# A change to a kernel

A Trainium2 kernel in Tile. Each change is traced through the code before it is run; then its result is given, and at the end why.

## The inputs

From the reference program:

~~~python
kernel_name = 'mk_gnn_preln_d2_gnn_r8_4c0f3e'
~~~

The reference program's inputs, by name, type and shape:

~~~text
x: float32 [12500, 160]
src: int32 [212500]
dst: int32 [212500]
edge_attr_16: float32 [212500, 16]
edge_attr_3: float32 [212500, 3]
edge_attr_4: float32 [212500, 4]
edge_attr_64: float32 [212500, 64]
node_vec1: float32 [12500, 1]
L0_gnn_Wfc1: float32 [16, 64]
L0_gnn_Wfc2: float32 [64, 192]
L0_gnn_Wsc0: float32 [64, 64]
L0_gnn_Wsc1: float32 [32, 32]
L0_gnn_Wl1_0: float32 [64, 64]
L0_gnn_Wl1_1: float32 [32, 32]
L0_gnn_Wl2_s: float32 [96, 64]
L0_gnn_Wl2_v: float32 [96, 32]
L0_gnn_Wa: float32 [96, 1]
L1_gnn_W_skip0: float32 [64, 96]
L1_gnn_W_skip1: float32 [32, 32]
L1_gnn_W_nl0: float32 [64, 64]
L1_gnn_W_nl1: float32 [32, 32]
L1_gnn_W_fc1: float32 [64, 64]
L1_gnn_W_fc2: float32 [64, 224]
L1_gnn_W_out_s: float32 [96, 96]
L1_gnn_W_out_v: float32 [128, 32]
~~~

## The kernel

This version passes the check below.

~~~python
import math
from contextlib import ExitStack
import concourse.bass as bass
import concourse.tile as tile
from concourse import mybir
from concourse.masks import make_identity
from concourse._compat import with_exitstack
F32 = mybir.dt.float32
BF16 = mybir.dt.bfloat16
I32 = mybir.dt.int32
AF = mybir.ActivationFunctionType
ALU = mybir.AluOpType
AX = mybir.AxisListType
PSUM = bass.MemoryType.PSUM
DRAM = bass.MemoryType.DRAM
P = 128
N = 12500
D = 160
S0, V1 = 64, 32
NB = 98
NP = P * NB
CB = 7
NCB = NB // CB
E = 212500
T = 1668
EP = T * P
PAD = N + 12
S = 3
NG = T // S
W = 32
HB = 160
HC = HB + 1
NQ = NG // 2
CQ = 2
G = 4
NQ1 = T // G
CT = 12
NCH = T // CT
CE = CT * P
CW = CT // S
K = 4
TR = NP
NT = NP + P
C0 = 385
C1 = 480
GV = 9
@with_exitstack
def gnn_kernel(ctx: ExitStack, tc: tile.TileContext, a, out):
    nc = tc.nc
    tt = nc.vector.tensor_tensor
    dram = ctx.enter_context(tc.tile_pool(name="dram", bufs=1, space=DRAM))
    const = ctx.enter_context(tc.tile_pool(name="const", bufs=1))
    fast = ctx.enter_context(ExitStack())
    res = fast.enter_context(tc.tile_pool(name="res", bufs=1))
    xr = res.tile([P, NB, D], F32, name="xr")
    xin = a["x"].rearrange("(p b) d -> p b d", b=NB)
    for c in range(NCB):
        nc.sync.dma_start(xr[:, c * CB:(c + 1) * CB, :], xin[:, c * CB:(c + 1) * CB, :])
    na = res.tile([P, NB], F32, name="na")
    nc.sync.dma_start(na, a["node_vec1"].rearrange("(p b) o -> p (b o)", b=NB))
    idx = {"src": res.tile([P, T], I32, name="idx_src")}
    nc.sync.dma_start(idx["src"], a["src_col"])
    where = res.tile([P, T], I32, name="where")
    fi = res.tile([P, NG], I32, name="fi")
    nc.sync.dma_start(fi, a["dst_ends"][0:1, :].to_broadcast([P, NG]))
    nw = res.tile([P, NCH], I32, name="nw")
    for k in range(CW):
        nc.sync.dma_start(nw[k * W:(k + 1) * W, :], a["win_first"][k:k + 1, :].to_broadcast([W, NCH]))
    ident = const.tile([P, P], F32, name="ident")
    make_identity(nc, ident)
    jp = const.tile([P, P], I32, name="jp")
    nc.gpsimd.iota(jp, pattern=[[1, P]], base=0, channel_multiplier=-1)
    before = const.tile([P, P], F32, name="before")
    nc.vector.tensor_scalar(before, jp, 0.0, None, op0=ALU.is_lt)
    tri = const.tile([P, 1], I32, name="tri")
    nc.gpsimd.iota(tri, pattern=[[1, 1]], base=TR, channel_multiplier=1)
    trash = const.tile([P, 1], F32, name="trash")
    nc.vector.tensor_copy(trash, tri)
    zero = const.tile([P, 4 * HC], F32, name="zero")
    nc.vector.memset(zero, 0.0)
    one = const.tile([P, 1], F32, name="one")
    nc.vector.memset(one, 1.0)
    oneb = const.tile([P, 1], BF16, name="oneb")
    nc.vector.memset(oneb, 1.0)
    wi = const.tile([P, W], I32, name="wi")
    nc.gpsimd.iota(wi, pattern=[[1, W]], base=0, channel_multiplier=0)
    inw = const.tile([P, W], F32, name="inw")
    nc.vector.tensor_copy(inw, wi)
    nf = res.tile([P, NCH], F32, name="nf")
    with tc.tile_pool(name="pm", bufs=1) as wk:
        pm = wk.tile([P, 1], I32, name="pm")
        nc.gpsimd.iota(pm, pattern=[[1, 1]], base=0, channel_multiplier=1)
        nc.vector.tensor_scalar(pm, pm, W - 1, None, op0=ALU.bitwise_and)
        tt(nf, nw, pm.to_broadcast([P, NCH]), ALU.add)
    def load(shape, src, name):
        t = const.tile(shape, F32, name=name)
        nc.scalar.dma_start(t, src)
        return t
    def scaled(t, s):
        nc.vector.tensor_scalar(t, t, s, None, op0=ALU.mult)
        return t
    w0_1 = const.tile([32, P], F32, name="w0_1")
    nc.vector.memset(w0_1, 0.0)
    w0_2 = const.tile([P, 192], F32, name="w0_2")
    for i in range(2):
        nc.scalar.dma_start(w0_1[i * 16:(i + 1) * 16, i * 64:(i + 1) * 64], a["L0_gnn_Wfc1"])
        for to, of, n in ((0, 64, 64), (64, 160, 32), (96, 0, 64), (160, 128, 32)):
            nc.scalar.dma_start(w0_2[i * 64:(i + 1) * 64, to:to + n], a["L0_gnn_Wfc2"][:, of:of + n])
    scaled(w0_1, 1.0 / 4.0)
    scaled(w0_2, 1.0 / 8.0)
    n0_s = const.tile([64, 2, 64], F32, name="n0_s")
    n0_v = const.tile([96, 2, 96], F32, name="n0_v")
    nc.vector.memset(n0_v, 0.0)
    for i, (s, v) in enumerate((("L0_gnn_Wl1_0", "L0_gnn_Wl1_1"), ("L0_gnn_Wsc0", "L0_gnn_Wsc1"))):
        nc.scalar.dma_start(n0_s[:, i, :], a[s])
        for m in range(3):
            nc.scalar.dma_start(n0_v[m * V1:(m + 1) * V1, i, m * V1:(m + 1) * V1], a[v])
    scaled(n0_s, 1.0 / 8.0)
    scaled(n0_v, 1.0 / math.sqrt(V1))
    o0_s = const.tile([96, 65], F32, name="o0_s")
    nc.scalar.dma_start(o0_s[:, 0:64], a["L0_gnn_Wl2_s"])
    nc.scalar.dma_start(o0_s[:, 64:65], a["L0_gnn_Wa"])
    scaled(o0_s[64:96], 1.0 / math.sqrt(3.0))
    o0_v = load([96, 32], a["L0_gnn_Wl2_v"], "o0_v")
    w1_1 = const.tile([P, P], F32, name="w1_1")
    nc.vector.memset(w1_1, 0.0)
    w1_2 = const.tile([P, 224], F32, name="w1_2")
    for i in range(2):
        nc.scalar.dma_start(w1_1[i * 64:(i + 1) * 64, i * 64:(i + 1) * 64], a["L1_gnn_W_fc1"])
        for to, of, n in ((0, 64, 64), (64, 0, 64), (128, 128, 32), (160, 192, 32), (192, 160, 32)):
            nc.scalar.dma_start(w1_2[i * 64:(i + 1) * 64, to:to + n], a["L1_gnn_W_fc2"][:, of:of + n])
    n1_s = const.tile([64, 160], F32, name="n1_s")
    nc.scalar.dma_start(n1_s[:, 0:64], a["L1_gnn_W_nl0"])
    nc.scalar.dma_start(n1_s[:, 64:160], a["L1_gnn_W_skip0"])
    n1_v = const.tile([96, 2, 96], F32, name="n1_v")
    nc.vector.memset(n1_v, 0.0)
    for i, v in enumerate(("L1_gnn_W_nl1", "L1_gnn_W_skip1")):
        for m in range(3):
            nc.scalar.dma_start(n1_v[m * V1:(m + 1) * V1, i, m * V1:(m + 1) * V1], a[v])
    o1_s = scaled(load([96, 96], a["L1_gnn_W_out_s"], "o1_s"), 1.0 / 32.0)
    o1_v = load([128, 32], a["L1_gnn_W_out_v"], "o1_v")
    scaled(o1_v[0:64], math.sqrt(3.0) / 32.0)
    scaled(o1_v[64:96], 1.0 / 32.0)
    scaled(o1_v[96:128], math.sqrt(1.5) / 32.0)
    ft0 = dram.tile([NP, D], F32, name="ft0")
    ft1 = dram.tile([NP, D], F32, name="ft1")
    sums = [dram.tile([NT, 4 * HC], F32, name=f"sums_{k}") for k in range(2)]
    acc1 = [dram.tile([NT, C1], F32, name=f"acc1_{k}") for k in range(K)]
    skip = dram.tile([NP, 192], F32, name="skip")
    def clear(t, cols, b0=0, n=NT // P):
        nc.sync.dma_start(t.rearrange("(p b) c -> p b c", p=P)[:, b0:b0 + n, :],
                          zero[:, None, :cols].to_broadcast([P, n, cols]))
    for k in range(2):
        clear(sums[k], 4 * HC)
    def blocks(t, c):
        return t[0:NP, :].rearrange("(p b) c -> p b c", b=NB)[:, c * CB:(c + 1) * CB, :]
    def stepped(v, i, by):
        ap = [list(x) for x in v.ap]
        ap[i][0] = by
        return bass.AP(tensor=v.tensor, offset=v.offset, ap=ap)
    def planes(v):
        return v.rearrange("p b (u m) -> p b m u", m=3)
    def split(v):
        return v.rearrange("p b (m u) -> p b m u", m=3)
    def normed(wk, xs, nb):
        mean = wk.tile([P, nb], F32, name="mean")
        nc.vector.tensor_reduce(mean, xs, AX.X, ALU.add)
        nc.vector.tensor_scalar(mean, mean, -1.0 / D, None, op0=ALU.mult)
        xc = wk.tile([P, nb, D], F32, name="xc", bufs=1)
        tt(xc[:, :, :S0], xs[:, :, :S0], mean[:, :, None].to_broadcast([P, nb, S0]), ALU.add)
        tt(split(xc[:, :, S0:]), planes(xs[:, :, S0:]),
           mean[:, :, None, None].to_broadcast([P, nb, 3, V1]), ALU.add)
        h = wk.tile([P, nb, D], F32, name="h")
        nc.scalar.activation(h, xc, AF.Square)
        var = wk.tile([P, nb], F32, name="var")
        nc.vector.tensor_reduce(var, h, AX.X, ALU.add)
        nc.vector.tensor_scalar(var, var, 1.0 / D, 1e-5, op0=ALU.mult, op1=ALU.add)
        nc.scalar.activation(var, var, AF.Sqrt)
        nc.vector.reciprocal(var, var)
        nc.vector.scalar_tensor_tensor(h, xc, 0.0, var[:, :, None].to_broadcast([P, nb, D]),
                                       op0=ALU.max, op1=ALU.mult)
        return h
    def node_chunk(wk, ps, xs, cb, emit):
        h = normed(wk, xs, cb)
        for b0 in range(0, cb, 4):
            nb = min(4, cb - b0)
            t0 = ps.tile([S0, 4, P], F32, name="t0", bufs=1)
            t1 = ps.tile([96, 4, P], F32, name="t1", bufs=1)
            for j in range(nb):
                nc.tensor.transpose(t0[:, j, :], h[:, b0 + j, :S0], ident)
                nc.tensor.transpose(t1[:, j, :], h[:, b0 + j, S0:], ident)
            h0 = wk.tile([S0, 4, P], F32, name="h0")
            h1 = wk.tile([96, 4, P], F32, name="h1")
            nc.vector.tensor_copy(h0[:, :nb], t0[:, :nb])
            nc.scalar.copy(h1[:, :nb], t1[:, :nb])
            for j in range(nb):
                emit(b0 + j, h0[:, j, :], h1[:, j, :])
    def first_maps(ps, h0, h1, f, x, an):
        nd = ps.tile([P, 2, D], F32, name="nd")
        nc.tensor.matmul(nd[:, :, :S0], h0, n0_s, start=True, stop=True)
        nc.tensor.matmul(nd[:, :, S0:], h1, n0_v, start=True, stop=True)
        nc.scalar.activation(f, nd[:, 0, :], AF.Copy, scale=an)
        x0, x1 = x[:, :S0], x[:, S0:].rearrange("p (u m) -> p u m", m=3)
        nc.vector.scalar_tensor_tensor(x0, nd[:, 1, :S0], an, x0, op0=ALU.mult, op1=ALU.add)
        nc.vector.scalar_tensor_tensor(
            x1, nd[:, 1, S0:].rearrange("p (m u) -> p u m", m=3), an, x1, op0=ALU.mult, op1=ALU.add)
    def second_maps(ps, h0, h1, f, sk):
        nd = ps.tile([P, 352], F32, name="nd")
        nc.tensor.matmul(nd[:, 0:64], h0, n1_s[:, 0:64], start=True, stop=True)
        nc.tensor.matmul(nd[:, 256:352], h0, n1_s[:, 64:160], start=True, stop=True)
        nc.tensor.matmul(nd[:, 64:256], h1, n1_v.rearrange("k i n -> k (i n)"), start=True, stop=True)
        nc.scalar.copy(f[:, 0:160], nd[:, 0:160])
        nc.scalar.copy(sk, nd[:, 160:352])
    with tc.tile_pool(name="nwk0", bufs=2) as wk, tc.tile_pool(name="nps0", bufs=2, space=PSUM) as ps:
        for c in range(NCB):
            f = wk.tile([P, CB, D], F32, name="f")
            def emit(b, h0, h1):
                n = c * CB + b
                first_maps(ps, h0, h1, f[:, b, :], xr[:, n, :], na[:, n:n + 1])
            node_chunk(wk, ps, xr[:, c * CB:(c + 1) * CB, :], CB, emit)
            nc.scalar.dma_start(blocks(ft0, c), f)
    def first_of(to, nd, node):
        nc.vector.tensor_scalar(nd, nd, 0.0, None, op0=ALU.is_equal)
        less = nd
        nc.vector.scalar_tensor_tensor(less, node, trash, nd, op0=ALU.subtract, op1=ALU.mult)
        nc.vector.tensor_scalar(to, less, trash, None, op0=ALU.add)
    def products(pr, wp, g, n):
        w = wp[:, 0:n].rearrange("p t (k u) -> p t k u", k=2)
        o = pr.rearrange("p t (k u) -> p t k u", k=2)
        tt(o[:, :, :, 0:S0], w[:, :, :, 0:S0], g[:, :, None, :S0].to_broadcast([P, n, 2, S0]), ALU.mult)
        tt(o[:, :, :, S0:].rearrange("p t k (m u) -> p t k m u", m=3),
           w[:, :, :, None, S0:96].to_broadcast([P, n, 2, 3, V1]),
           split(g[:, :, S0:])[:, :, None].to_broadcast([P, n, 2, 3, V1]), ALU.mult)
    def weights0(wp, hs, a_, n, keep):
        for j in range(n):
            keep(nc.tensor.matmul(wp[:, j].rearrange("p (k u) -> p k u", k=2)[:, :, 0:96],
                                  hs[a_ * 64:(a_ + 1) * 64, j * P:(j + 1) * P], w0_2[a_ * 64:(a_ + 1) * 64],
                                  start=True, stop=True))
    def keep(i):
        tc.keep_in_program_order(i)
    hidden = {"write": None}
    def row(gr, most):
        traced = nc.cur_bb.bb.instructions
        n = len(traced)
        v = nc.sync.value_load(fi[0:1, gr:gr + 1], min_val=0, max_val=most)
        if hidden["write"] is not None:
            for i in traced[n:]:
                if "TensorLoad" in type(i).__name__:
                    tc.add_manual_dep(i, hidden["write"].ins.name, mybir.DependencyInfo(
                        mybir.DependencyClass.NoSync, mybir.DependencyReason.DATA), reason="order")
        return v
    with ExitStack() as st:
        ep = st.enter_context(tc.tile_pool(name="ep0", bufs=1))
        ld = st.enter_context(tc.tile_pool(name="ld0", bufs=2))
        gp = st.enter_context(tc.tile_pool(name="gp0", bufs=6))
        wk = st.enter_context(tc.tile_pool(name="wk0", bufs=4))
        ps = st.enter_context(tc.tile_pool(name="ps0", bufs=1, space=PSUM))
        sh = ep.tile([P, T, 4], F32, name="sh")
        nc.sync.dma_start(sh, a["ea4"])
        dst = ep.tile([P, T], I32, name="dst")
        nc.sync.dma_start(dst, a["dst_col"])
        srcf = ep.tile([P, T], F32, name="srcf")
        nc.vector.tensor_copy(srcf, idx["src"])
        at = ep.tile([P, NG, S], F32, name="at")
        tt(at, dst.rearrange("p (g s) -> p g s", s=S),
           fi[:, :, None].to_broadcast([P, NG, S]), ALU.subtract)
        atf = at.rearrange("p g s -> p (g s)")
        def summed(gr, hit, fac, pr):
            ag = ps.tile([P, 2 * HB + 1], F32, name="ag", bufs=2)
            for j in range(S):
                keep(nc.tensor.matmul(ag[0:W, 2 * HB:], hit[:, j], oneb, start=j == 0, stop=j == S - 1))
            for j in range(S):
                keep(nc.tensor.matmul(ag[:, 0:2 * HB], fac[:, j].rearrange("p m w -> p (m w)"), pr[:, j, :],
                                      start=j == 0, stop=j == S - 1))
            so = wk.tile([P, HC], F32, name="so", bufs=4)
            nc.scalar.copy(so, ag[:, 0:HC])
            nc.scalar.copy(so[0:W], ag[0:W, HB:])
            n0 = row(gr, NP - W)
            hidden["write"] = nc.sync.dma_start(
                sums[gr % 2][bass.ds(n0, W), :].rearrange("n (m c) -> m n c", m=4), so)
        def hide(q):
            if q >= NQ:
                return
            if q % CQ == 0:
                hidden["ft"] = ld.tile([32, CQ * S * P], F32, name="ft")
                nc.sync.dma_start(hidden["ft"], a["ea16"][:, q * S * P:(q + CQ) * S * P])
            hp = ps.tile([P, S * P], F32, name="hp", bufs=2)
            keep(nc.tensor.matmul(hp, w0_1, hidden["ft"][:, q % CQ * S * P:(q % CQ + 1) * S * P],
                                  start=True, stop=True))
            hidden[q] = wk.tile([P, S * P], F32, name="hs")
            nc.scalar.activation(hidden[q], hp, AF.Silu)
        hide(0)
        last = None
        for gr in range(NG):
            q, a_ = divmod(gr, 2)
            t0 = gr * S
            g = gp.tile([P, S, D], F32, name="g")
            for j in range(S):
                nc.gpsimd.indirect_dma_start(
                    out=g[:, j, :], out_offset=None, in_=ft0[:, :],
                    in_offset=bass.IndirectOffsetOnAxis(ap=idx["src"][:, t0 + j:t0 + j + 1], axis=0))
            hit = wk.tile([P, S, W], BF16, name="hit")
            tt(hit, inw[:, None, :].to_broadcast([P, S, W]),
               atf[:, t0:t0 + S, None].to_broadcast([P, S, W]), ALU.is_equal)
            fac = wk.tile([P, S, 4, W], F32, name="fac")
            tt(fac, hit[:, :, None, :].to_broadcast([P, S, 4, W]),
               sh[:, t0:t0 + S, :, None].to_broadcast([P, S, 4, W]), ALU.mult)
            wp = ps.tile([P, S, 256], F32, name="wp", bufs=2)
            weights0(wp, hidden[q], a_, S, keep)
            if a_:
                hide(q + 1)
            if last:
                summed(*last)
            if gr % CW == 0:
                hidden["rows"] = ld.tile([P, CE], I32, name="rows")
                nc.sync.dma_start(hidden["rows"], a["src_row"][:, t0 * P:t0 * P + CE].to_broadcast([P, CE]))
                hidden["nd"] = wk.tile([P, CT], F32, name="nd", bufs=2)
            for j in range(S):
                u = gr % CW * S + j
                seen = wk.tile([P, P], F32, name="seen", bufs=2)
                nc.vector.scalar_tensor_tensor(seen, hidden["rows"][:, u * P:(u + 1) * P], srcf[:, t0 + j:t0 + j + 1],
                                               before, op0=ALU.is_equal, op1=ALU.mult,
                                               accum_out=hidden["nd"][:, u:u + 1])
            k, b0 = divmod(gr // CW * 3, NT // P)
            if gr % CW == 1 and k < K:
                clear(acc1[k], C1, b0, 3)
            if gr % CW == CW - 1:
                first_of(where[:, t0 + S - CT:t0 + S], hidden["nd"], srcf[:, t0 + S - CT:t0 + S])
            pr = wk.tile([P, S, 2 * HB], F32, name="pr")
            products(pr, wp, g, S)
            last = gr, hit, fac, pr
        summed(*last)
    def mapped(wk, ps, s, nv, wv, ws, v0=0):
        s0 = 0 if v0 else 3 * nv
        tp = ps.tile([P, 4, P], F32, name="tp")
        for m in range(3):
            nc.tensor.transpose(tp[:nv, m, :], s[:, v0 + m * nv:v0 + (m + 1) * nv], ident)
        nc.tensor.transpose(tp[:96, 3, :], s[:, s0:s0 + 96], ident)
        st = wk.tile([P, 4, P], F32, name="st")
        nc.scalar.copy(st[:nv, 0:3], tp[:nv, 0:3])
        nc.vector.tensor_copy(st[:96, 3], tp[:96, 3])
        n = 96 + ws.shape[1]
        y = ps.tile([P, n], F32, name="y")
        for m in range(3):
            nc.tensor.matmul(y[:, m * V1:(m + 1) * V1], st[:nv, m, :], wv, start=True, stop=True)
        nc.tensor.matmul(y[:, 96:n], st[:96, 3, :], ws, start=True, stop=True)
        return y
    def first_factor(al, cnt, nav):
        nc.vector.tensor_scalar(al, cnt, 1.0, None, op0=ALU.max)
        nc.vector.reciprocal(al, al)
        tt(al, al, nav, ALU.mult)
        tt(al, al, al, ALU.mult)
    def first_out(wk, y, al, x):
        by = wk.tile([P, 1], F32, name="by")
        nc.vector.tensor_scalar(by, y[:, 160:161], al, 1.0 / 96.0, op0=ALU.mult, op1=ALU.mult)
        x0, x1 = x[:, :S0], x[:, S0:].rearrange("p (u m) -> p u m", m=3)
        nc.vector.scalar_tensor_tensor(x0, y[:, 96:160], by, x0, op0=ALU.mult, op1=ALU.add)
        nc.vector.scalar_tensor_tensor(
            x1, y[:, 0:96].rearrange("p (m u) -> p u m", m=3), by, x1, op0=ALU.mult, op1=ALU.add)
    ok = const.tile([1, 1], I32, name="ok")
    with tc.tile_pool(name="okw", bufs=1) as wk, tc.tile_pool(name="okp", bufs=1, space=PSUM) as ps:
        bad = wk.tile([P, 1], F32, name="bad")
        e0 = wk.tile([P, T], I32, name="e0")
        e1 = wk.tile([P, T], I32, name="e1")
        nc.sync.dma_start(e0, a["dst_row"].rearrange("o (p t) -> (o p) t", p=P))
        nc.sync.dma_start(e1, a["dst_next"].rearrange("o (p t) -> (o p) t", p=P))
        fall = wk.tile([P, T], F32, name="fall")
        tt(fall, e1, e0, ALU.is_lt)
        nc.vector.tensor_reduce(bad, fall, AX.X, ALU.add)
        ends = wk.tile([1, 2, NG], I32, name="ends")
        nc.sync.dma_start(ends, a["dst_ends"].rearrange("(o k) g -> o k g", o=1))
        d = wk.tile([1, 2, NG], F32, name="d")
        tt(d[:, 0], ends[:, 1], ends[:, 0], ALU.subtract)
        nc.vector.tensor_scalar(d[:, 0], d[:, 0], W - 0.5, None, op0=ALU.is_gt)
        nc.vector.memset(d[:, 1], 0.0)
        tt(d[:, 1, 0:NG - 2], ends[:, 0, 2:NG], ends[:, 0, 0:NG - 2], ALU.subtract)
        nc.vector.tensor_scalar(d[:, 1, 0:NG - 4], d[:, 1, 0:NG - 4], W - 0.5, None, op0=ALU.is_lt)
        real = wk.tile([1, 2], F32, name="real")
        nc.vector.tensor_scalar(real, ends[:, 0, NG - 2:NG], N - 0.5, None, op0=ALU.is_lt)
        nc.vector.tensor_scalar(d[:, 1, NG - 4:NG - 2], d[:, 1, NG - 4:NG - 2], W - 0.5, None, op0=ALU.is_lt)
        tt(d[:, 1, NG - 4:NG - 2], d[:, 1, NG - 4:NG - 2], real, ALU.mult)
        over = wk.tile([1, 1], F32, name="over")
        nc.vector.tensor_reduce(over, d.rearrange("o k g -> o (k g)"), AX.X, ALU.add)
        tot = ps.tile([1, 1], F32, name="tot")
        nc.tensor.matmul(tot, bad, one, start=True, stop=True)
        tt(over, over, tot, ALU.add)
        nc.vector.tensor_copy(ok, over)
    with tc.tile_pool(name="nwk1", bufs=2) as wk, tc.tile_pool(name="nps1", bufs=2, space=PSUM) as ps:
        for c in range(NCB):
            rows = []
            for k in range(2):
                t = wk.tile([P, CB, 4 * HC], F32, name="rows", bufs=3)
                nc.sync.dma_start(t, blocks(sums[k], c))
                rows.append(t.rearrange("p b (m c) -> p b m c", m=4))
            s = wk.tile([P, CB, C0 - 1], F32, name="s")
            vec = split(s[:, :, 0:288])
            tt(vec[:, :, :, 0:S0], rows[0][:, :, 1:4, 0:S0], rows[1][:, :, 1:4, 0:S0], ALU.add)
            tt(vec[:, :, :, S0:96], split(rows[0][:, :, 0, S0:HB]), split(rows[1][:, :, 0, S0:HB]), ALU.add)
            tt(s[:, :, 288:352], rows[0][:, :, 0, 0:S0], rows[1][:, :, 0, 0:S0], ALU.add)
            dots = [rows[k][:, :, 1 + m, S0 + m * V1:S0 + (m + 1) * V1] for m in range(3) for k in range(2)]
            n1 = s[:, :, 352:384]
            tt(n1, dots[0], dots[1], ALU.add)
            for d in dots[2:]:
                tt(n1, n1, d, ALU.add)
            al = wk.tile([P, CB], F32, name="al")
            tt(al, rows[0][:, :, 0, HB], rows[1][:, :, 0, HB], ALU.add)
            first_factor(al, al, na[:, c * CB:(c + 1) * CB])
            for b in range(CB):
                y = mapped(wk, ps, s[:, b, :], 96, o0_v, o0_s)
                n = c * CB + b
                first_out(wk, y, al[:, b:b + 1], xr[:, n, :])
            f = wk.tile([P, CB, D], F32, name="f")
            sk = wk.tile([P, CB, 192], F32, name="sk")
            node_chunk(wk, ps, xr[:, c * CB:(c + 1) * CB, :], CB,
                       lambda b, h0, h1: second_maps(ps, h0, h1, f[:, b, :], sk[:, b, :]))
            nc.sync.dma_start(blocks(ft1, c), f)
            nc.sync.dma_start(blocks(skip, c), sk)
    def directions(su, r, ea, n):
        sq = su.tile([P, n, 3], F32, name="sq3")
        tt(sq, ea, ea, ALU.mult)
        no = su.tile([P, n], F32, name="no")
        nc.vector.tensor_reduce(no, sq, AX.X, ALU.add)
        nc.scalar.activation(no, no, AF.Sqrt)
        nc.vector.reciprocal(no, no)
        tt(r.rearrange("p m t -> p t m"), ea, no[:, :, None].to_broadcast([P, n, 3]), ALU.mult)
    def turned(r7, r, n, keep=lambda i: i):
        keep(nc.scalar.copy(r7[:, 0:6].rearrange("p (k m) t -> p k m t", m=3),
                            r[:, None, :, :].to_broadcast([P, 2, 3, n])))
        keep(nc.scalar.copy(r7[:, 6:7], r[:, 0:1]))
    def spread(xs, xv, g, keep=lambda i: i):
        keep(nc.scalar.copy(xs, g[:, :, 0:S0]))
        v = g[:, :, S0:D].rearrange("p t (m u) -> p m t u", u=V1)
        keep(nc.scalar.copy(xv[:, 0:6:2], v))
        keep(nc.scalar.copy(xv[:, 6:9:2], v[:, 0:2]))
    def second_messages(wk, wp, xs, xv, r7, n, keep=lambda i: i):
        def ttk(*args):
            keep(tt(*args))
        msg = wk.tile([P, n, S0 + C1], F32, name="msg", bufs=3 if n > 1 else 1)
        vec = split(msg[:, :, S0 + 96:])
        ttk(msg[:, :, 0:128].rearrange("p t (k u) -> p t k u", k=2),
           wp[:, :, 0:128].rearrange("p t (k u) -> p t k u", k=2),
           xs[:, :, None, :].to_broadcast([P, n, 2, S0]), ALU.mult)
        ttk(vec[:, :, :, 0:S0], msg[:, :, None, 0:S0].to_broadcast([P, n, 3, S0]),
           r7[:, 0:3, :, None].to_broadcast([P, 3, n, S0]).rearrange("p m t u -> p t m u"), ALU.mult)
        pp = wk.tile([P, 3, 3, n, V1], F32, name="pp", bufs=1)
        ttk(pp, stepped(xv[:, None, 0:6:2].to_broadcast([P, 3, 3, n, V1]), 1, 2 * n * V1),
           stepped(r7[:, None, 0:3, :, None].to_broadcast([P, 3, 3, n, V1]), 1, 2 * n), ALU.mult)
        dot = wk.tile([P, n, V1], F32, name="dot", bufs=1)
        ttk(wp[:, :, 0:V1], pp[:, 0, 0], pp[:, 0, 1], ALU.add)
        ttk(dot, wp[:, :, 0:V1], pp[:, 0, 2], ALU.add)
        ttk(msg[:, :, S0 + 64:S0 + 96], wp[:, :, 192:224], dot, ALU.mult)
        ttk(xv[:, 1:6:2], pp[:, 1], pp[:, 2], ALU.subtract)
        ttk(vec[:, :, :, S0:].rearrange("p t m (c u) -> p t m c u", u=V1),
           wp[:, :, None, 128:192].rearrange("p t o (c u) -> p t o c u", u=V1).to_broadcast([P, n, 3, 2, V1]),
           xv[:, 0:6].rearrange("p (m c) t u -> p t m c u", c=2), ALU.mult)
        return msg
    def alike(wk, rows, to, n, keep=lambda i: i):
        same = wk.tile([P, n, P], F32, name="same")
        keep(tt(same, rows.rearrange("p (t e) -> p t e", e=P), to[:, :, None].to_broadcast([P, n, P]),
                ALU.is_equal))
        return same
    def places(wk, rows, to, less, n):
        same = alike(wk, rows, to, n)
        dup = wk.tile([P, n, P], F32, name="dup")
        tt(dup, same, before[:, None, :].to_broadcast([P, n, P]), ALU.mult)
        nd = wk.tile([P, n], F32, name="ndup")
        nc.vector.tensor_reduce(nd, dup, AX.X, ALU.add)
        nc.vector.scalar_tensor_tensor(nd, nd, 0.0, less, op0=ALU.is_equal, op1=ALU.mult)
        where = wk.tile([P, n], I32, name="where", bufs=3)
        nc.vector.tensor_scalar(where, nd, trash, None, op0=ALU.add)
        return same, where
    with ExitStack() as st:
        ep = st.enter_context(tc.tile_pool(name="ep1", bufs=1))
        r = ep.tile([P, 3, T], F32, name="r")
        with tc.tile_pool(name="su1", bufs=2) as su:
            n = T // 12
            for i in range(12):
                ea = su.tile([P, n, 3], F32, name="ea")
                nc.sync.dma_start(ea, a["ea3"][:, i * n * 3:(i + 1) * n * 3])
                directions(su, r[:, :, i * n:(i + 1) * n], ea, n)
        ld = st.enter_context(tc.tile_pool(name="ld1", bufs=2))
        gp = st.enter_context(tc.tile_pool(name="gp1", bufs=3))
        wk = st.enter_context(tc.tile_pool(name="wk1", bufs=2))
        ps = st.enter_context(tc.tile_pool(name="ps1", bufs=1, space=PSUM))
        part = {}
        def sources(ch):
            if ch < NCH:
                part["rows", ch] = ld.tile([P, CE], I32, name="rows")
                nc.sync.dma_start(part["rows", ch], a["src_row"][:, ch * CE:(ch + 1) * CE].to_broadcast([P, CE]))
        def loads(ch):
            if ch >= NCH:
                return
            ft = ld.tile([P, CT // 2 * P], F32, name="ft")
            nc.sync.dma_start(ft, a["ea64"][:, ch * (CT // 2 * P):(ch + 1) * (CT // 2 * P)])
            to = ld.tile([P, S * P], I32, name="to")
            fw = ld.tile([P, D], F32, name="fw", bufs=3)
            for k in range(CW):
                e = ch * CE + k * S * P
                nc.sync.dma_start(to[k * W:(k + 1) * W, :], a["dst_row"][:, e:e + S * P].to_broadcast([W, S * P]))
                hidden["write"] = nc.sync.dma_start(fw[k * W:(k + 1) * W, :], ft1[bass.ds(row(ch * CW + k, NP - W), W), :])
            part["ft", ch], part["to", ch], part["fw", ch] = ft, to, fw
        def picks(ch):
            if ch < NCH:
                pick = ld.tile([P, S, P], F32, name="pick")
                keep(nc.vector.tensor_scalar(pick.rearrange("p t e -> p (t e)"), part["to", ch], nf[:, ch:ch + 1],
                                             None, op0=ALU.is_equal))
                part["pick", ch] = pick
        def hide(q):
            if q >= NQ1:
                return
            ch, k = divmod(q, CT // G)
            hp = ps.tile([P, 2 * P], F32, name="hp")
            keep(nc.tensor.matmul(hp, w1_1, part["ft", ch][:, k * 2 * P:(k + 1) * 2 * P], start=True, stop=True))
            part["hs", q] = wk.tile([P, 2 * P], F32, name="hs", bufs=3)
            keep(nc.scalar.activation(part["hs", q], hp, AF.Relu))
        def weights(q, c):
            if q >= NQ1:
                return
            if c == 0:
                part["wp", q] = ps.tile([P, G, 256], F32, name="wp", bufs=2)
            for h in range(2):
                keep(nc.tensor.matmul(part["wp", q][:, 2 * h + c, :224],
                                      part["hs", q][h * 64:(h + 1) * 64, c * P:(c + 1) * P],
                                      w1_2[h * 64:(h + 1) * 64], start=True, stop=True))
        def picked(q, i):
            if q >= NQ1:
                return
            ch, k = divmod(q, CT // G)
            if i == 0:
                part["xs", q] = gp.tile([P, G, S0], F32, name="xs")
                part["xv", q] = gp.tile([P, GV, G, V1], F32, name="xv")
            cut = S - k * G % S
            lo, hi = (cut, G) if i else (0, cut)
            gs = ps.tile([P, S, D], F32, name="gs")
            for j in range(lo, hi):
                u, v = divmod(k * G + j, S)
                keep(nc.tensor.matmul(gs[:, j - lo, :], part["pick", ch][u * W:(u + 1) * W, v, :],
                                      part["fw", ch][u * W:(u + 1) * W, :], start=True, stop=True))
            spread(part["xs", q][:, lo:hi], part["xv", q][:, :, lo:hi], gs[:, 0:hi - lo], keep)
        def turns(q):
            if q < NQ1:
                few = part["wp", q][:, 0, 224:256].rearrange("p (c t) -> p c t", t=G)
                turned(few[:, 0:7], r[:, :, q * G:(q + 1) * G], G, keep)
                keep(nc.scalar.copy(few[:, 7], idx["src"][:, q * G:(q + 1) * G]))
                part["few", q] = few
        def scattered(q, j, same, msg):
            sm = ps.tile([P, C1], F32, name="sm", bufs=2)
            keep(nc.tensor.matmul(sm, same[:, j, :], msg[:, j, S0:], start=True, stop=True))
            o = wk.tile([P, C1], F32, name="o", bufs=8)
            keep(nc.scalar.copy(o, sm))
            t = q * G + j
            nc.gpsimd.indirect_dma_start(
                out=acc1[t % K][:, :], out_offset=bass.IndirectOffsetOnAxis(ap=where[:, t:t + 1], axis=0),
                in_=o, in_offset=None, compute_op=ALU.add)
        sources(0)
        loads(0)
        loads(1)
        picks(0)
        picks(1)
        for q in range(4):
            hide(q)
        for q in range(3):
            if q < 2:
                weights(q, 0)
                weights(q, 1)
                turns(q)
            picked(q, 0)
            picked(q, 1)
        for q in range(NQ1):
            ch, k = divmod(q, CT // G)
            t0 = q * G
            if k == 0:
                sources(ch + 1)
                loads(ch + 2)
            if (q + 4) % (CT // G) == 0:
                picks((q + 4) // (CT // G))
            same = alike(wk, part["rows", ch][:, k * G * P:(k + 1) * G * P], part["few", q][:, 7], G, keep)
            msg = second_messages(wk, part["wp", q], part["xs", q], part["xv", q], part["few", q][:, 0:7], G, keep)
            scattered(q, 0, same, msg)
            weights(q + 2, 0)
            scattered(q, 1, same, msg)
            picked(q + 3, 0)
            weights(q + 2, 1)
            scattered(q, 2, same, msg)
            picked(q + 3, 1)
            turns(q + 2)
            scattered(q, 3, same, msg)
            hide(q + 4)
    def second_out(wk, s, xs, n):
        sig = wk.tile([P, n, 96], F32, name="sig")
        nc.scalar.activation(sig, s[:, :, 96:192], AF.Sigmoid)
        tt(s[:, :, 96:160], s[:, :, 96:160], sig[:, :, 0:64], ALU.mult)
        tt(split(s[:, :, 0:96]), split(s[:, :, 0:96]), sig[:, :, None, 64:96].to_broadcast([P, n, 3, V1]), ALU.mult)
        y = wk.tile([P, n, D], F32, name="yo")
        tt(y[:, :, :S0], xs[:, :, :S0], s[:, :, 96:160], ALU.add)
        tt(planes(y[:, :, S0:]), planes(xs[:, :, S0:]), split(s[:, :, 0:96]), ALU.add)
        return y
    with tc.tile_pool(name="fwk", bufs=2) as wk, tc.tile_pool(name="fps", bufs=2, space=PSUM) as ps:
        for c in range(NCB):
            s = wk.tile([P, CB, 192], F32, name="s")
            nc.sync.dma_start(s, blocks(skip, c))
            half = []
            for i in range(0, K, 2):
                t = wk.tile([P, 2, CB, C1], F32, name="half", bufs=3)
                for k in range(2):
                    nc.sync.dma_start(t[:, k], blocks(acc1[i + k], c))
                half.append(t)
            a0 = half[0]
            for t in half[1:]:
                tt(a0, a0, t, ALU.add)
            tt(a0[:, 0], a0[:, 0], a0[:, 1], ALU.add)
            for b in range(CB):
                y = mapped(wk, ps, a0[:, 0, b, :], 128, o1_v, o1_s, 96)
                tt(s[:, b, :], y, s[:, b, :], ALU.add)
            y = second_out(wk, s, xr[:, c * CB:(c + 1) * CB, :], CB)
            nc.sync.dma_start(out.rearrange("(p b) d -> p b d", b=NB)[:, c * CB:(c + 1) * CB, :], y)
    fast.close()
    gft0 = dram.tile([NP, D], F32, name="gft0")
    gft1 = dram.tile([NP, D], F32, name="gft1")
    gx = dram.tile([NP, D], F32, name="gx")
    gskip = dram.tile([NP, 192], F32, name="gskip")
    gacc0 = dram.tile([NT, C0], F32, name="gacc0")
    gacc1 = dram.tile([NT, C1], F32, name="gacc1")
    def column(flat, e):
        return flat[:, bass.ds(e, P)].rearrange("o (p c) -> (o p) c", c=1)
    def general_tile(wk, ps, e, at, to, table, fcols, hs, w2, wn, acc, cols, message):
        ia = wk.tile([P, 1], I32, name="ia")
        nc.sync.dma_start(ia, column(a[at + "_row"], e))
        it = wk.tile([P, 1], I32, name="it")
        nc.sync.dma_start(it, column(a[to + "_row"], e))
        rows = wk.tile([P, P], I32, name="rows")
        nc.sync.dma_start(rows, a[to + "_row"][:, bass.ds(e, P)].to_broadcast([P, P]))
        g = wk.tile([P, 1, fcols], F32, name="g")
        nc.gpsimd.indirect_dma_start(out=g[:, 0, :], out_offset=None, in_=table[:, :],
                                     in_offset=bass.IndirectOffsetOnAxis(ap=ia, axis=0))
        less = wk.tile([P, 1], F32, name="less")
        nc.vector.tensor_scalar(less, it, trash, None, op0=ALU.subtract)
        same, where = places(wk, rows, it, less, 1)
        wp = ps.tile([P, 1, 256], F32, name="wp")
        nc.tensor.matmul(wp[:, 0, :wn], hs, w2, start=True, stop=True)
        msg = message(wp, g)
        sm = ps.tile([P, cols], F32, name="sm")
        nc.tensor.matmul(sm, same[:, 0, :], msg[:, 0, msg.shape[2] - cols:], start=True, stop=True)
        o = wk.tile([P, cols], F32, name="o")
        nc.scalar.copy(o, sm)
        nc.gpsimd.indirect_dma_start(out=acc[:, :], out_offset=bass.IndirectOffsetOnAxis(ap=where, axis=0),
                                     in_=o, in_offset=None, compute_op=ALU.add)
    flag = nc.values_load(ok[0:1, 0:1], min_val=0, max_val=1 << 20)
    with tc.If(flag > 0):
        with tc.tile_pool(name="gwk", bufs=1) as wk, tc.tile_pool(name="gps", bufs=1, space=PSUM) as ps:
            clear(gacc0, C0)
            clear(gacc1, C1)
            w2p = wk.tile([64, 192], F32, name="w2p")
            nc.sync.dma_start(w2p, a["L0_gnn_Wfc2"])
            scaled(w2p, 1.0 / 8.0)
            with tc.For_i(0, NB) as b:
                x = wk.tile([P, 1, D], F32, name="x")
                nc.sync.dma_start(x[:, 0, :], a["x"][bass.ds(b * P, P), :])
                nav = wk.tile([P, 1], F32, name="nav")
                nc.sync.dma_start(nav, a["node_vec1"][bass.ds(b * P, P), :])
                f = wk.tile([P, D], F32, name="f")
                node_chunk(wk, ps, x, 1, lambda _, h0, h1: first_maps(ps, h0, h1, f, x[:, 0, :], nav))
                nc.sync.dma_start(gft0[bass.ds(b * P, P), :], f)
                nc.sync.dma_start(gx[bass.ds(b * P, P), :], x[:, 0, :])
            with tc.For_i(0, NQ) as q:
                ft = wk.tile([32, S * P], F32, name="ft0")
                nc.sync.dma_start(ft, a["ea16"][:, bass.ds(q * (S * P), S * P)])
                sh = wk.tile([P, 2 * S, 4], F32, name="shg")
                nc.sync.dma_start(sh.rearrange("p t c -> p (t c)"), a["ea4"][:, bass.ds(q * (2 * S * 4), 2 * S * 4)])
                for a_ in range(2):
                    hp = ps.tile([64, S * P], F32, name="hp")
                    nc.tensor.matmul(hp, w0_1[:, a_ * 64:(a_ + 1) * 64], ft, start=True, stop=True)
                    hs = wk.tile([64, S * P], F32, name="hs")
                    nc.scalar.activation(hs, hp, AF.Silu)
                    for j in range(S):
                        t = a_ * S + j
                        def message(wp, g):
                            s_ = sh[:, t:t + 1, :]
                            msg = wk.tile([P, 1, C0], F32, name="msg0")
                            vec = split(msg[:, :, 0:288])
                            e1 = split(g[:, :, S0:])
                            we = wk.tile([P, 1, 2, S0], F32, name="we")
                            tt(we, wp[:, :, 0:128].rearrange("p t (k u) -> p t k u", k=2),
                               g[:, :, None, :S0].to_broadcast([P, 1, 2, S0]), ALU.mult)
                            shb = s_[:, :, 1:4, None]
                            tt(vec[:, :, :, 0:64], we[:, :, 1:2, :].to_broadcast([P, 1, 3, S0]),
                               shb.to_broadcast([P, 1, 3, S0]), ALU.mult)
                            tt(msg[:, :, 288:352], we[:, :, 0, :], s_[:, :, 0:1].to_broadcast([P, 1, S0]), ALU.mult)
                            ev = wk.tile([P, 1, 3, V1], F32, name="ev")
                            tt(ev, e1, shb.to_broadcast([P, 1, 3, V1]), ALU.mult)
                            dot = wk.tile([P, 1, V1], F32, name="dot")
                            tt(dot, ev[:, :, 0, :], ev[:, :, 1, :], ALU.add)
                            tt(dot, dot, ev[:, :, 2, :], ALU.add)
                            tt(msg[:, :, 352:384], wp[:, :, 160:192], dot, ALU.mult)
                            w2s = wk.tile([P, 1, V1], F32, name="w2s")
                            tt(w2s, wp[:, :, 128:160], s_[:, :, 0:1].to_broadcast([P, 1, V1]), ALU.mult)
                            tt(vec[:, :, :, 64:96], w2s[:, :, None, :].to_broadcast([P, 1, 3, V1]), e1, ALU.mult)
                            nc.vector.memset(msg[:, :, 384:385], 1.0)
                            return msg
                        general_tile(wk, ps, q * (2 * S * P) + t * P, "src", "dst", gft0, D,
                                     hs[:, j * P:(j + 1) * P], w2p, 192, gacc0, C0, message)
            with tc.For_i(0, NB) as b:
                s = wk.tile([P, C0], F32, name="s0")
                nc.sync.dma_start(s, gacc0[bass.ds(b * P, P), :])
                x = wk.tile([P, 1, D], F32, name="x")
                nc.sync.dma_start(x[:, 0, :], gx[bass.ds(b * P, P), :])
                nav = wk.tile([P, 1], F32, name="nav")
                nc.sync.dma_start(nav, a["node_vec1"][bass.ds(b * P, P), :])
                al = wk.tile([P, 1], F32, name="al")
                first_factor(al, s[:, 384:385], nav)
                first_out(wk, mapped(wk, ps, s, 96, o0_v, o0_s), al, x[:, 0, :])
                f = wk.tile([P, D], F32, name="f1")
                sk = wk.tile([P, 192], F32, name="sk")
                node_chunk(wk, ps, x, 1, lambda _, h0, h1: second_maps(ps, h0, h1, f, sk))
                nc.sync.dma_start(gft1[bass.ds(b * P, P), :], f)
                nc.sync.dma_start(gskip[bass.ds(b * P, P), :], sk)
                nc.sync.dma_start(gx[bass.ds(b * P, P), :], x[:, 0, :])
            with tc.For_i(0, T // G) as q:
                ft = wk.tile([P, 2 * P], F32, name="ft1")
                nc.sync.dma_start(ft, a["ea64"][:, bass.ds(q * (2 * P), 2 * P)])
                ea = wk.tile([P, G, 3], F32, name="ea")
                nc.sync.dma_start(ea.rearrange("p t c -> p (t c)"), a["ea3"][:, bass.ds(q * (G * 3), G * 3)])
                r = wk.tile([P, 3, G], F32, name="r")
                directions(wk, r, ea, G)
                hp = ps.tile([P, 2 * P], F32, name="hp")
                nc.tensor.matmul(hp, w1_1, ft, start=True, stop=True)
                hs = wk.tile([P, 2 * P], F32, name="hs1")
                nc.scalar.activation(hs, hp, AF.Relu)
                for j in range(G):
                    h, c = divmod(j, 2)
                    def message(wp, g):
                        xs = wk.tile([P, 1, S0], F32, name="xs")
                        xv = wk.tile([P, GV, 1, V1], F32, name="xv")
                        spread(xs, xv, g)
                        r7 = wk.tile([P, 7, 1], F32, name="r7")
                        turned(r7, r[:, :, j:j + 1], 1)
                        return second_messages(wk, wp, xs, xv, r7, 1)
                    general_tile(wk, ps, q * (G * P) + j * P, "dst", "src", gft1, D,
                                 hs[h * 64:(h + 1) * 64, c * P:(c + 1) * P], w1_2[h * 64:(h + 1) * 64],
                                 224, gacc1, C1, message)
            with tc.For_i(0, NB) as b:
                s = wk.tile([P, 1, 192], F32, name="s1")
                nc.sync.dma_start(s[:, 0, :], gskip[bass.ds(b * P, P), :])
                agg = wk.tile([P, C1], F32, name="agg")
                nc.sync.dma_start(agg, gacc1[bass.ds(b * P, P), :])
                x = wk.tile([P, 1, D], F32, name="x")
                nc.sync.dma_start(x[:, 0, :], gx[bass.ds(b * P, P), :])
                tt(s[:, 0, :], mapped(wk, ps, agg, 128, o1_v, o1_s, 96), s[:, 0, :], ALU.add)
                y = second_out(wk, s, x, 1)
                nc.sync.dma_start(out[bass.ds(b * P, P), :], y[:, 0, :])
def kernel(**inputs):
    import numpy as np
    import concourse.bacc as bacc
    from concourse.bass_utils import run_bass_kernel_spmd
    def padded(v, rows, fill):
        v = np.asarray(v)
        return np.concatenate([v, np.full((rows - v.shape[0], *v.shape[1:]), fill, v.dtype)])
    def columns(v):
        v = v.reshape(T, P, *v.shape[1:])
        return np.ascontiguousarray(np.swapaxes(v, 0, 1)).reshape(P, -1)
    arrays = {k: np.ascontiguousarray(v) for k, v in inputs.items() if k[:2] in ("L0", "L1")}
    arrays["x"] = padded(inputs["x"], NP, 0)
    arrays["node_vec1"] = padded(inputs["node_vec1"], NP, 0)
    for n in ("src", "dst"):
        v = padded(inputs[n], EP, PAD)
        arrays[n + "_col"] = columns(v)
        arrays[n + "_row"] = v.reshape(1, EP)
    arrays["dst_next"] = np.append(v[1:], v[-1:]).reshape(1, EP)
    arrays["dst_ends"] = np.ascontiguousarray(v.reshape(NG, S * P)[:, [0, -1]].T)
    arrays["win_first"] = np.ascontiguousarray(arrays["dst_ends"][0].reshape(NCH, CW).T)
    arrays["ea4"] = columns(padded(inputs["edge_attr_4"], EP, 0))
    arrays["ea3"] = columns(padded(inputs["edge_attr_3"], EP, 1))
    v = padded(inputs["edge_attr_16"], EP, 0).reshape(NQ, 2, S * P, 16)
    arrays["ea16"] = np.ascontiguousarray(v.transpose(1, 3, 0, 2)).reshape(32, NQ * S * P)
    v = padded(inputs["edge_attr_64"], EP, 0).reshape(NQ1, 2, 2 * P, 64)
    arrays["ea64"] = np.ascontiguousarray(v.transpose(1, 3, 0, 2)).reshape(P, NQ1 * 2 * P)
    nc = bacc.Bacc("TRN2", target_bir_lowering=False, num_devices=1)
    aps = {k: nc.dram_tensor("in_" + k, v.shape, mybir.dt.from_np(v.dtype), kind="ExternalInput").ap()
           for k, v in arrays.items()}
    out = nc.dram_tensor("out", (NP, D), F32, kind="ExternalOutput").ap()
    with tile.TileContext(nc) as tc:
        gnn_kernel(tc, aps, out)
    r = run_bass_kernel_spmd(nc, [{"in_" + k: v for k, v in arrays.items()}], core_ids=[0])
    return r.results[0]["out"][:N]
~~~

## The check

Each version is built for the chip and then run in the instruction-level simulator with its race detector on. The run must end, and the outputs must be finite and agree with the reference within bounds. A version can fail by a data race, a semaphore race, a deadlock, NaN or inf, wrong values, a read of memory that it has not written, or a refusal by the build. The simulator fills memory that was never written with NaN and refuses most reads of bytes that still belong to an earlier tile. Tile gives a tile its slot at its first write; tiles of one tag take their slots in the order in which the code first writes them, while other ready work may be reordered; a deadlock over slots is found when the kernel is built.

## Change 1, to the kernel above

~~~diff
--- before.py
+++ after.py
@@ -32,6 +32,7 @@
 HC = HB + 1
 NQ = NG // 2
 CQ = 2
+HALF = (0, 1, 5), (2, 3, 4)
 G = 4
 NQ1 = T // G
 CT = 12
@@ -231,10 +232,11 @@
         tt(o[:, :, :, S0:].rearrange("p t k (m u) -> p t k m u", m=3),
            w[:, :, :, None, S0:96].to_broadcast([P, n, 2, 3, V1]),
            split(g[:, :, S0:])[:, :, None].to_broadcast([P, n, 2, 3, V1]), ALU.mult)
-    def weights0(wp, hs, a_, n, keep):
-        for j in range(n):
+    def weights0(wp, hs, a_, keep):
+        for j in (0, 2, 1):
+            h, c = [(h, HALF[h].index(a_ * S + j)) for h in range(2) if a_ * S + j in HALF[h]][0]
             keep(nc.tensor.matmul(wp[:, j].rearrange("p (k u) -> p k u", k=2)[:, :, 0:96],
-                                  hs[a_ * 64:(a_ + 1) * 64, j * P:(j + 1) * P], w0_2[a_ * 64:(a_ + 1) * 64],
+                                  hs[h * 64:(h + 1) * 64, c * P:(c + 1) * P], w0_2[h * 64:(h + 1) * 64],
                                   start=True, stop=True))
     def keep(i):
         tc.keep_in_program_order(i)
@@ -266,15 +268,16 @@
            fi[:, :, None].to_broadcast([P, NG, S]), ALU.subtract)
         atf = at.rearrange("p g s -> p (g s)")
         def summed(gr, hit, fac, pr):
-            ag = ps.tile([P, 2 * HB + 1], F32, name="ag", bufs=2)
+            ag = ps.tile([P, HC], F32, name="ag")
             for j in range(S):
-                keep(nc.tensor.matmul(ag[0:W, 2 * HB:], hit[:, j], oneb, start=j == 0, stop=j == S - 1))
+                keep(nc.tensor.matmul(ag[:, 0:HB], fac[:, j].rearrange("p m w -> p (m w)"), pr[:, j, 0:HB],
+                                      start=j == 0, stop=j == S - 1))
             for j in range(S):
-                keep(nc.tensor.matmul(ag[:, 0:2 * HB], fac[:, j].rearrange("p m w -> p (m w)"), pr[:, j, :],
-                                      start=j == 0, stop=j == S - 1))
-            so = wk.tile([P, HC], F32, name="so", bufs=4)
-            nc.scalar.copy(so, ag[:, 0:HC])
-            nc.scalar.copy(so[0:W], ag[0:W, HB:])
+                keep(nc.tensor.matmul(ag[0:W, 0:HB], fac[:, j, 0], pr[:, j, HB:], start=j == 0, stop=j == S - 1))
+            for j in range(S):
+                keep(nc.tensor.matmul(ag[0:W, HB:], hit[:, j], oneb, start=j == 0, stop=j == S - 1))
+            so = wk.tile([P, HC], F32, name="so")
+            nc.scalar.copy(so, ag)
             n0 = row(gr, NP - W)
             hidden["write"] = nc.sync.dma_start(
                 sums[gr % 2][bass.ds(n0, W), :].rearrange("n (m c) -> m n c", m=4), so)
@@ -284,15 +287,20 @@
             if q % CQ == 0:
                 hidden["ft"] = ld.tile([32, CQ * S * P], F32, name="ft")
                 nc.sync.dma_start(hidden["ft"], a["ea16"][:, q * S * P:(q + CQ) * S * P])
-            hp = ps.tile([P, S * P], F32, name="hp", bufs=2)
+            hp = ps.tile([P, S * P], F32, name="hp")
             keep(nc.tensor.matmul(hp, w0_1, hidden["ft"][:, q % CQ * S * P:(q % CQ + 1) * S * P],
                                   start=True, stop=True))
             hidden[q] = wk.tile([P, S * P], F32, name="hs")
             nc.scalar.activation(hidden[q], hp, AF.Silu)
+        def weights(gr):
+            if gr < NG:
+                hidden["wp", gr] = ps.tile([P, S, 256], F32, name="wp", bufs=3)
+                weights0(hidden["wp", gr], hidden[gr // 2], gr % 2, keep)
         hide(0)
-        last = None
+        hide(1)
+        weights(0)
+        weights(1)
         for gr in range(NG):
-            q, a_ = divmod(gr, 2)
             t0 = gr * S
             g = gp.tile([P, S, D], F32, name="g")
             for j in range(S):
@@ -305,12 +313,12 @@
             fac = wk.tile([P, S, 4, W], F32, name="fac")
             tt(fac, hit[:, :, None, :].to_broadcast([P, S, 4, W]),
                sh[:, t0:t0 + S, :, None].to_broadcast([P, S, 4, W]), ALU.mult)
-            wp = ps.tile([P, S, 256], F32, name="wp", bufs=2)
-            weights0(wp, hidden[q], a_, S, keep)
-            if a_:
-                hide(q + 1)
-            if last:
-                summed(*last)
+            weights(gr + 2)
+            if gr % 2 == 0:
+                hide(gr // 2 + 2)
+            pr = wk.tile([P, S, 2 * HB], F32, name="pr")
+            products(pr, hidden["wp", gr], g, S)
+            summed(gr, hit, fac, pr)
             if gr % CW == 0:
                 hidden["rows"] = ld.tile([P, CE], I32, name="rows")
                 nc.sync.dma_start(hidden["rows"], a["src_row"][:, t0 * P:t0 * P + CE].to_broadcast([P, CE]))
@@ -326,10 +334,6 @@
                 clear(acc1[k], C1, b0, 3)
             if gr % CW == CW - 1:
                 first_of(where[:, t0 + S - CT:t0 + S], hidden["nd"], srcf[:, t0 + S - CT:t0 + S])
-            pr = wk.tile([P, S, 2 * HB], F32, name="pr")
-            products(pr, wp, g, S)
-            last = gr, hit, fac, pr
-        summed(*last)
     def mapped(wk, ps, s, nv, wv, ws, v0=0):
         s0 = 0 if v0 else 3 * nv
         tp = ps.tile([P, 4, P], F32, name="tp")
@@ -673,7 +677,7 @@
                     hs = wk.tile([64, S * P], F32, name="hs")
                     nc.scalar.activation(hs, hp, AF.Silu)
                     for j in range(S):
-                        t = a_ * S + j
+                        t = HALF[a_][j]
                         def message(wp, g):
                             s_ = sh[:, t:t + 1, :]
                             msg = wk.tile([P, 1, C0], F32, name="msg0")
@@ -770,8 +774,8 @@
     arrays["win_first"] = np.ascontiguousarray(arrays["dst_ends"][0].reshape(NCH, CW).T)
     arrays["ea4"] = columns(padded(inputs["edge_attr_4"], EP, 0))
     arrays["ea3"] = columns(padded(inputs["edge_attr_3"], EP, 1))
-    v = padded(inputs["edge_attr_16"], EP, 0).reshape(NQ, 2, S * P, 16)
-    arrays["ea16"] = np.ascontiguousarray(v.transpose(1, 3, 0, 2)).reshape(32, NQ * S * P)
+    v = padded(inputs["edge_attr_16"], EP, 0).reshape(NQ, 2 * S, P, 16)[:, HALF]
+    arrays["ea16"] = np.ascontiguousarray(v.transpose(1, 4, 0, 2, 3)).reshape(32, NQ * S * P)
     v = padded(inputs["edge_attr_64"], EP, 0).reshape(NQ1, 2, 2 * P, 64)
     arrays["ea64"] = np.ascontiguousarray(v.transpose(1, 3, 0, 2)).reshape(P, NQ1 * 2 * P)
     nc = bacc.Bacc("TRN2", target_bir_lowering=False, num_devices=1)
~~~

### Trace

1. The hunks, in order:
   - `HALF = (0, 1, 5), (2, 3, 4)` is new.
   - `weights0` takes j in order 0, 2, 1 and picks row half h and column block c of `hs` from `HALF`.
   - `summed`: `ag` shrinks from [P, 321] with two slots to [P, HC] = [128, 161] with one. There are three matmul groups, and one copy to `so` replaces two.
   - `hide`: `hp` goes from two slots to one. A new `weights(gr)` puts `wp` on three slots.
   - The prologue and loop run `weights` two groups ahead and `hide` two pairs ahead. `products` and `summed` now run in the same trip.
   - The fallback takes `t = HALF[a_][j]`, and the host rearranges `ea16`.

2. PSUM space. Before: `ag` one bank × 2, `hp` (1536 B) one × 2, `wp` (3 × 256 × 4 = 3072 B) two × 2, in all 8. After: `ag` 1, `hp` 1, `wp` 2 × 3 = 6, in all 8. This fits exactly.

3. Host layout against device indices. The reshape gives [NQ, 6, P, 16]; indexing with `[:, HALF]` gives [NQ, 2, 3, P, 16]. `transpose(1, 4, 0, 2, 3)` gives [2, 16, NQ, 3, P], hence 32 rows of NQ·384 columns. Row half h, block c therefore holds tile `HALF[h][c]`. In `weights0`, a_=0 gives tiles 0, 1, 2 at (h,c) = (0,0), (0,1), (1,0); a_=1 gives tiles 3, 4, 5 at (1,1), (1,2), (0,2). Each lookup finds the tile it names. The fallback computes half a_ of `hs` with block j and takes edge tile `HALF[a_][j]`, and `sh` is indexed by the same t. The data agree.

4. Do two row tiles now meet in one PSUM bank? `hs[h * 64:(h + 1) * 64, ...]` places the matmul at rows 0 or 64. `wp[:, 0]` and `wp[:, 1]` occupy bytes 0–2047 of the tile, bank one; `wp[:, 2]` lies in bank two. For a_=0, j=0 and j=1 both have h=0 and j=2 has h=1. For a_=1, j=0 and j=1 have h=1 and j=2 has h=0. Each bank sees a single row tile within a group, so the order 0, 2, 1 alternates rows across different banks. On slot reuse, the `products` read of the old tile stands between the two writers. The second start in bank one clears bits and not data, as the Trainium skill's PSUM page states, and no accumulation is open there. No conflict arises.

5. Slots and order. The prologue runs hide(0), hide(1), weights(0), weights(1). At gr=0, weights(2) needs hidden[1], which is present; then hide(2) runs. At gr=1, weights(3) also uses hidden[1]. At gr=2, weights(4) uses hidden[2], and hide(3) follows. Middle trip gr=100: weights(102) uses hidden[51], made at gr=98. Late trips: gr=553 calls weights(555), using hidden[277], made at gr=550; gr=552 calls hide(278), which returns because NQ=278; weights(556) returns. `wp` for gr+2 takes the slot of gr−1, whose `products` was traced in the previous trip. `hs` has four slots and spans at most about three live pairs. `ft` has two slots, each read by two consecutive hides. PE order is weights(gr+2), hide, then `summed(gr)`: the last waits for `products(gr)`, which needs the earlier `wp` only. A single `ag` waits for the ScalarE copy of the previous trip, and that copy waits on nothing later in PE order. No cycle appears.

6. The groups in `ag`. Group one writes `ag[:, 0:HB]`, partitions 0–127, columns 0–159, from k=0 products. Group two writes `ag[0:W, 0:HB]`, starting with j==0, so it overwrites the m=0 partitions 0–31 with the k=1 products. Does it clear sums that group one still needs? Group one is finished, and matmuls complete in program order. The first-flag clears bits in quadrant 0 only. The old code also took m=0 from `ag[0:W, HB:]`, so the values agree. Group three writes `ag[0:W, HB:]`, partitions 0–31, column 160, after group two has finished. The operands are legal: `fac[:, j, 0]` is [P, 32] F32 against F32 `pr`, and `hit` with `oneb` are both BF16.

7. The evacuation: `nc.scalar.copy(so, ag)` reads the whole [128, 161]. Who writes column 160 on partitions 32–127? Group one ends at column 159, while groups two and three stop at partition 31. No line writes those 96 words. In the old code, `ag[:, 0:2 * HB]` covered columns 0–319 on all 128 partitions, so `ag[:, 0:HC]` was wholly written; only the narrower matmul exposes the column.

8. Could something else have filled it? The skill's PSUM page says a matmul sets the written bits for its quadrant and columns and leaves other data untouched; group three reaches quadrant 0 only. No memset of `ag` exists. With one slot, the first trip finds either virgin PSUM (NaN) or bytes of the tiles of pool `nps0`, which occupied banks earlier. Later trips find the same bytes, since nothing ever writes them under `ag`.

9. Would the values matter downstream? `so` goes whole to `sums`, and column HB of m=1..3 lands there. The second node pass reads `rows[0][:, :, 1:4, 0:S0]`, `0, 0:S0`, `0, S0:HB`, the dots up to column S0+96 = 160 exclusive, and `0, HB` for m=0. The stray column is never used, so the output would stay finite and correct. The fault lies in the ScalarE read itself, which the stated check refuses as unwritten or foreign bytes.

10. Weighing. The layout, row tiles, slots and PSUM space hold. The copy of `ag` at gr=0 reads 96 words of column 160 that no instruction writes, on every schedule. The forecast is a read of unwritten or stale PSUM at the first `nc.scalar.copy(so, ag)`; NaN travelling through `so` is the second possibility.

Verdict before the run: it reads memory that it has not written, or goes out of bounds (chance of passing: 8 in 100).

### Result

The version read memory that it had not written, or went out of bounds.

~~~text
RuntimeError: Attempt to read data for psum tensor ag_1453 (id: 161) accessed memory that's partially uninitialized
~~~

## Trying a fix

Steps 7 and 8 found this: `ag_1453` in the message is the PSUM tile `ag`, whose column 160 stays unwritten on partitions 32–127. Since `so` is stored whole, narrowing the copy alone would not do; the repair here defines that column. Group one can write `HC` columns, as `pr` has 320.

~~~diff
--- before.py
+++ after.py
@@ -271,5 +271,5 @@
             ag = ps.tile([P, HC], F32, name="ag")
             for j in range(S):
-                keep(nc.tensor.matmul(ag[:, 0:HB], fac[:, j].rearrange("p m w -> p (m w)"), pr[:, j, 0:HB],
+                keep(nc.tensor.matmul(ag, fac[:, j].rearrange("p m w -> p (m w)"), pr[:, j, 0:HC],
                                       start=j == 0, stop=j == S - 1))
             for j in range(S):
~~~

Group one now writes all 161 columns on 128 partitions, so the copy and the store read only written words. Group three starts afresh and replaces column 160 on partitions 0–31 with the count; elsewhere the column holds a finite value that nobody reads. PSUM stays at 8 banks and no slot changes. What remains is a second fault in the reordered loop, hidden until now by the stop at the first copy. Chance of passing: 86 in 100.

The patched version passed the check.

The run confirms that the wider first group gives the copy and the store written words; the patched version was not run on a chip. This cures the fault and gives up nothing of the change beyond one more column in three matmuls per trip. The forecast's "a finite value that nobody reads" is false: the copy, the store and the loads of `rows` read it, and no arithmetic uses it. Its "What remains is a second fault in the reordered loop" named a risk, and the run that passed showed no such fault. Clearing that column of `ag` by a memset in each trip is another place to mend.

## Why change 1 failed

The rule is the check's own: no read of unwritten memory. In the passing kernel the matmul into `ag[:, 0:2 * HB]` filled columns 0–319 on every partition, so its copy of `ag[:, 0:HC]` met written words alone.

On a chip (not run) the stray words would land in column HB of m=1..3 in `sums`, where the printed arithmetic on `rows` never uses them. Only the checker objects.

The trace in hindsight. The forecast before the first run was right. Step 7 decided it, and step 9 correctly found the column unused downstream. Step 8's "finds either virgin PSUM (NaN) or bytes of the tiles of pool `nps0`" left the source open, and the message settles that the words count as unwritten. The second possibility, NaN through `so`, did not come first. The patched version passed with the loop order, the slots and the host layout of the change in place, which agrees with steps 2 to 6.

To carry over. When a matmul into a PSUM tile is narrowed or split by partitions, compare the rectangle each later copy reads with the union of what the matmuls and any other instructions have written to that tile before it, and follow any column left out through the copy's destination to the DMA.
